# A change to a kernel

A Trainium2 kernel in raw Bass. Each change is traced through the code before it is run; then its result is given, and at the end why.

## The inputs

From the reference program:

~~~python
kernel_name = 'mk_audio_tower_d4_tok_audfeat256_r4_5cafc8'
~~~

The reference program's inputs, by name, type and shape:

~~~text
x: float32 [16, 1536, 64]
L0_tok_ln_g: float32 [64]
L0_tok_ln_b: float32 [64]
L0_tok_Wq: float32 [64, 64]
L0_tok_bq: float32 [64]
L0_tok_Wk: float32 [64, 64]
L0_tok_bk: float32 [64]
L0_tok_Wv: float32 [64, 64]
L0_tok_bv: float32 [64]
L0_tok_Wo: float32 [64, 64]
L0_tok_bo: float32 [64]
L0_attn_alpha: float32 [1]
L0_attn_dyt_w: float32 [64]
L0_attn_dyt_b: float32 [64]
L0_attn_w_in: float32 [128, 64]
L0_attn_b_in: float32 [128]
L0_attn_w_q: float32 [1, 128]
L0_attn_b_q: float32 [1]
L0_attn_w_k: float32 [1, 128]
L0_attn_b_k: float32 [1]
L0_attn_A: float32 [16, 16]
L0_attn_Bp: float32 [1, 1, 16]
L0_attn_Cp: float32 [128, 16]
L0_attn_conv_w: float32 [128, 1, 4]
L0_attn_w_out: float32 [64, 128]
L0_attn_b_out: float32 [64]
L0_ffn_sW1: float32 [64, 64]
L0_ffn_sb1: float32 [64]
L0_ffn_sW2: float32 [64, 128]
L0_ffn_sb2: float32 [128]
L0_ffn_sW3: float32 [128, 64]
L0_ffn_sb3: float32 [64]
L0_ffn_eW1: float32 [4, 64, 128]
L0_ffn_eb1: float32 [4, 128]
L0_ffn_eW2: float32 [4, 128, 64]
L0_ffn_eb2: float32 [4, 64]
L0_ffn_eW3: float32 [4, 64, 64]
L0_ffn_eb3: float32 [4, 64]
L0_ffn_gW: float32 [64, 4]
L0_ffn_gb: float32 [4]
L1_attn_w_qkv: float32 [192, 64]
L1_attn_w_proj: float32 [64, 64]
L1_attn_b_proj: float32 [64]
L1_attn_temperature: float32 [1]
L1_ffn_gamma: float32 [64]
L1_ffn_beta: float32 [64]
L1_ffn_Wr: float32 [64, 8]
L1_ffn_br: float32 [8]
L1_ffn_W1: float32 [8, 64, 128]
L1_ffn_b1: float32 [8, 128]
L1_ffn_W2: float32 [8, 128, 64]
L1_ffn_b2: float32 [8, 64]
L2_attn_Wq: float32 [64, 64]
L2_attn_Wk: float32 [64, 64]
L2_attn_Wv: float32 [64, 64]
L2_ffn_ln1_w: float32 [64]
L2_ffn_ln2_w: float32 [64]
L2_ffn_wq: float32 [64, 64]
L2_ffn_wk: float32 [32, 64]
L2_ffn_wv: float32 [32, 64]
L2_ffn_wo: float32 [64, 64]
L2_ffn_router_w: float32 [8, 64]
L2_ffn_w1: float32 [8, 170, 64]
L2_ffn_w2: float32 [8, 64, 170]
L2_ffn_w3: float32 [8, 170, 64]
L3_attn_Wq: float32 [64, 64]
L3_attn_bq: float32 [64]
L3_attn_Wk: float32 [64, 64]
L3_attn_bk: float32 [64]
L3_attn_Wv: float32 [64, 64]
L3_attn_bv: float32 [64]
L3_attn_scale: float32 [1]
L3_ffn_gate_w: float32 [64, 16]
L3_ffn_gate_b: float32 [16]
L3_ffn_w1: float32 [16, 64, 128]
L3_ffn_b1: float32 [16, 128]
L3_ffn_w2: float32 [16, 128, 64]
L3_ffn_b2: float32 [16, 64]
L3_ffn_gamma: float32 [64]
L3_ffn_beta: float32 [64]
~~~

## The kernel

This version passes the check below. Parts that the changes do not touch are left out, as marked.

~~~python
from contextlib import ExitStack
import concourse.bass as bass
from concourse import mybir
F32 = mybir.dt.float32
BF16 = mybir.dt.bfloat16
U32 = mybir.dt.uint32
ALU = mybir.AluOpType
ACT = mybir.ActivationFunctionType
AX = mybir.AxisListType
P = 128
CLIPS, ROWS, DIM = 16, 1536, 64
TOK = ROWS // 3
NT = TOK // P
LANES = 2
TURNS = CLIPS // LANES
HEADS, HD = 8, 8
EPS = 1e-5
# ... lines 18 to 61 left out
    at, out = 0, {}
# ... lines 63 to 76 left out
    at, out = 0, []
# ... lines 78 to 83 left out
class Signal:
    def __init__(self, name, sem, known, noted):
        self.name, self.sem, self.known, self.noted, self.count = name, sem, known, noted, 0
    def inc(self, *event):
        self.count += 1
        self.noted[(self.name, event)] = self.count
        return self.sem, 1
    def at(self, *event):
        assert not self.known or (self.name, event) in self.known, (self.name, event)
        return self.sem, self.known.get((self.name, event), 1)
# ... lines 94 to 117 left out
    def filled(self, *key):
        slot, uses, _ = self.where(key)
        return self.filled_sems[slot], uses
# ... lines 121 to 128 left out
        self.pairs, self.single = pairs, single
# ... lines 130 to 132 left out
        self.place, self.last, self.at = {}, {}, 0
        uses, sums, at = [0] * self.count, [0] * self.count, 0
# ... lines 135 to 149 left out
        bank, self.at = self.next(self.at, width)
# ... lines 151 to 168 left out
def finish(eng, instruction, sig, *event):
    if isinstance(sig, Banks):
        instruction.then_inc(*sig.free(*event))
        eng.wait_ge(*sig.read(*event))
    else:
        instruction.then_inc(*sig.inc(*event))
        eng.wait_ge(sig.sem, sig.count)
def audio_tower(nc, x, wsplit, wwhole, wbias, skew, out, known, noted):
    ctx = ExitStack()
    with ctx:
        def sb(name, shape, dt=F32):
            return ctx.enter_context(nc.sbuf_tensor(name, shape, dt))
        def semaphore(name):
            return ctx.enter_context(nc.semaphore(name))
        turn_sems = []
        def turn_semaphore(name):
            turn_sems.append(semaphore(name))
            return turn_sems[-1]
        def signal(name):
            return Signal(name, turn_semaphore(name), known, noted)
# ... lines 189 to 191 left out
        pair = Halves("pair", pair_t, turned_t, [turn_semaphore(f"half{i}_filled") for i in range(7)],
                      [turn_semaphore(f"half{i}_freed") for i in range(7)], known, noted)
# ... lines 194 to 198 left out
        bias_p = sb("bias_p", [64, 3, 192], BF16)
# ... lines 200 to 209 left out
        identb = sb("identb", [P, P], BF16)
# ... lines 211 to 213 left out
        minus_half = sb("minus_half", [P, 12])
# ... lines 215 to 223 left out
        def W(name, rows=P, a=0, b=None):
            at, n = WHOLE_AT[name]
            if at >= KEPT:
                return lanes[0].arena[0:rows, at - KEPT:at - KEPT + n]
            return whole[0:rows, at + a:at + (n if b is None else b)]
# ... lines 229 to 233 left out
        class Lane:
            def __init__(self, n):
# ... lines 236 to 238 left out
                self.h, self.base, self.normed = [rows[:, 256 * k:256 * k + 256].rearrange("p (t d) -> p t d", t=NT)
                                                  for k in range(3)]
                self.small = rows[:, 768:1536].rearrange("p (a t e) -> p a t e", a=12, t=NT)
                self.stat = sb(f"stat_{n}", [P, 4, 12])
                self.xt0 = sb(f"xt0_{n}", [P, 3, 512], BF16)
                self.v64 = sb(f"v64_{n}", [P, NT, 65])
# ... lines 245 to 251 stand in the diff
                self.qs = part(0, 1024).rearrange("p (a c) -> p a c", a=2)
                self.ks = part(1024, 2048).rearrange("p (a c) -> p a c", a=4)
                self.v = part(4096, 2 * NT * 72).rearrange("p (s t h d) -> p s t h d", s=2, t=NT, h=8)
                self.hid = part(0, 4096).rearrange("p (a c) -> p a c", a=8)
# ... lines 256 to 265 stand in the diff
                self.xt = [self.xt0[:, :, :]] + [rows[:, 768 * k:768 * k + 768].bitcast(BF16).rearrange("p (a c) -> p a c", a=3)
                                                 for k in range(2)]
        prob_t = sb("prob_t", [P, 4096])
        lanes = [Lane(n) for n in range(LANES)]
# ... lines 270 to 274 left out
        y_t = lanes[0].arena[:, 4096:6144].rearrange("p (a c) -> p a c", a=2)
        mc_t = sb("mc_t", [P, 2, NT, P])
        q2_t = sb("q2_t", [P, 2, 512])
        prob = [prob_t[:, 1024 * k:1024 * k + 1024] for k in range(4)]
        o_t = sb("o_t", [P, 2, 512])
        recip16 = sb("recip16", [P, NT, 4])
# ... lines 281 to 286 stand in the diff
        staged = [semaphore("staged0"), semaphore("staged1")]
        placed = semaphore("placed")
        packed = [semaphore("packed0"), semaphore("packed1")]
        set_v = start_signal("set_v")
# ... lines 291 to 296 stand in the diff
        go = {e: semaphore(f"go_{e}") for e in ("pe", "act", "dve", "pool")}
        clip_loaded = [semaphore(f"clip_loaded{n}") for n in range(LANES)]
        def next_turn(eng, name):
# ... lines 300 to 314 stand in the diff
        prob_used = signal("prob_used")
        att_ready = signal("att_ready")
        act_req = signal("act_req")
        act_rsp = signal("act_rsp")
        pe_req = signal("pe_req")
        gates_ready = signal("gates_ready")
        hid_a = signal("hid_a")
        hid_p = signal("hid_p")
        hid_used = signal("hid_used")
        acc_copied = signal("acc_copied")
        out_ready = signal("out_ready")
# ... lines 326 to 337 left out
        ATT = {
            "tok": [(n, src, g) for n in range(LANES) for src in range(2) for g in range(2)],
# ... lines 340 to 342 left out
        PIECES = {
            "tok": [("q", 0), ("k", 0), ("v", 1), ("k", 1), ("v", 2)],
# ... lines 345 to 347 left out
        LATER = {"tok": 2, "l1": 1, "causal": 0}
        def strip(h):
            return slice(32 * h, 32 * h + 32)
        ORDER = {
            "tok": ("e0 m1 t e3 m2 e1 m3 m0 e2 w", "m1 m3 e2 o m0 w e0 e3 m2 e1", "s m1 m0 e3 e2 e0 e1 m3 w m2", "e0 m1 e2 m3 m0 e1 w e3 m2"),
# ... lines 353 to 363 left out
        def last(st, name, tile):
            return strips_in_turn(st, name, tile)[-1]
        def run_schedule(st, do):
            units = len(ATT[st])
            for step in range(4 * units + 8):
                if step % max(LATER[st], 1) == 0 and step // max(LATER[st], 1) < len(PIECES[st]) and "h" in do:
                    if LATER[st]:
                        do["h"](lanes[1], PIECES[st][step // LATER[st]])
# ... lines 372 to 380 left out
        def _(pe):
            for k in range(8):
                T = 1 << k
                n = min(T, TOPK - T)
                pe.wait_ge(*set_v.at("power", k))
                pe.matmul(pair_t[0][0:NST, 0:n], power_t[:, :], kern[:, 0:n], start=True, stop=True)
                pe.matmul(pair_t[1][0:NST, 0:NST], power_t[:, :], power[:, :], start=True, stop=True)
# ... lines 388 to 403 stand in the diff
            def project(st, L, what, src, w, tiles=2):
                ps = pair.take(pe, st, L.n, what)
                for j in range(tiles):
# ... lines 407 to 421 left out
            def piece(st, L, what):
# ... lines 423 to 425 left out
                src = {"q": 0, "k": what[1] + 1, "v": what[1]}[what[0]] if st == "tok" else 0
                wait_xt(st, L.n, src)
                if what[0] == "v":
                    values(st, L, what[1], dict(tok="t_v", l1="l1_v", causal="c_v")[st], 32 if st == "causal" else 64)
                elif st == "causal":
                    project(st, L, what, 0, [("c_" + what[0],), ("c_" + what[0] + "s",)])
                else:
                    w = ("t_" if st == "tok" else "l1_") + what[0]
                    project(st, L, what, src, [(w, 128 * g, 128 * g + 128) for g in range(2)])
            def attention(st):
                units = ATT[st]
                def qk(i):
                    n, src, g = units[i]
                    L = lanes[n]
                    return L.qs[:, g, :], L.ks[:, g if st != "tok" else 2 * src + g, :]
# ... lines 441 to 461 left out
                def turn_maxima(i):
                    if st == "l1":
                        pe.wait_ge(*maxima_ready.at(st, i))
                    else:
                        pe.wait_ge(*pair.read(st, i, "m", 3, last(st, "m", 3)))
# ... lines 467 to 486 left out
                def weigh(i, jt):
                    n, src, g = units[i]
                    L = lanes[n]
                    pe.wait_ge(*pair.read(st, i, "e", jt, last(st, "e", jt)))
# ... lines 491 to 501 left out
                    mm.then_inc(*prob_used.inc(st, i, jt))
# ... lines 503 to 511 left out
                run_schedule(st, dict(h=lambda L, what: piece(st, L, what), m=scores, M=scores_diagonal, t=turn_maxima, e=shifted,
                                      E=shifted_diagonal, w=weigh, s=turn_outputs))
# ... lines 514 to 613 left out
            def ffn0(L):
# ... lines 615 to 649 left out
                pe.matmul(heads_t[L.half, :], f0_w3[:, 1, :], L.att[:, 1, :], start=False, stop=True).then_inc(*hid_used.inc(st, n, 0))
                yield
                out_rows(st, L)
            def ffn_relu(st, L, g, E, w1, w2, sel):
# ... lines 654 to 670 left out
                for a in range(E // 2):
# ... lines 672 to 678 left out
                    pe.matmul(heads_t[L.half, :], W(w2, P, e * 64 + 64, e * 64 + 128), L.hid[:, e % 8 + 1, :], start=False,
                              stop=e + 2 == E).then_inc(*hid_used.inc(st, n, a))
# ... lines 681 to 755 left out
            def ffn2(L):
# ... lines 757 to 778 left out
                for a in range(-(-NC2 // 2)):
                    two = range(2 * a, min(2 * a + 2, NC2))
# ... lines 781 to 784 left out
                    for c in two:
                        rows = cols(c).stop - cols(c).start
                        mm = pe.matmul(heads_t[L.half, :], f2_w2[0:rows, c, :], L.hid[0:rows, c % 8, :], start=c == 0, stop=c + 1 == NC2)
                        if c + 1 < two.stop:
                            yield
                    mm.then_inc(*hid_used.inc(st, n, a))
# ... lines 791 to 799 left out
            with pe.Fori(0, TURNS) as turn:
                for st in STAGES:
                    if st not in ATT:
                        in_turn([dict(sparse=sparse, ffn0=ffn0, l2=l2_attn, ffn2=ffn2, l3=l3_attn, ffn1=ffn1, ffn3=ffn3)[st](L)
                                 for L in lanes])
                    else:
                        in_turn([turn_all(st, L) for L in lanes])
                        attention(st)
                        in_turn([out_heads(st, L, {"tok": "t_wo", "l1": "l1_wo", "causal": "c_wo"}[st]) for L in lanes])
                next_turn(pe, "pe")
        @block.scalar
        def _(act):
            def copy(o, i, scale=1.0):
                return act.activation(o, i, ACT.Copy, scale=scale)
            act.wait_ge(loaded, 160)
            act.activation(sig_c[:, :], W("a_Cp"), ACT.Sigmoid).then_inc(*set_a.inc("c"))
            act.activation(sig_b[:, :], W("a_BpT", NST), ACT.Sigmoid).then_inc(*set_a.inc("b"))
            act.wait_ge(*set_v.at("sel"))
            copy(sel0[:, :, :].rearrange("p a (j d) -> p (a j) d", j=2), sel8s[:, 0:4].unsqueeze(2).broadcast_to([P, 4, 64]))
            copy(sel1[:, :, :], sel8s[:, :].unsqueeze(2).broadcast_to([P, 8, P]))
            copy(sel2[:, :, :], sel8s[:, :].unsqueeze(2).broadcast_to([P, 8, HID]))
# ... lines 821 to 831 stand in the diff
                    copy(L.xt[src][:, 0:2, :].rearrange("p a b -> p (a b)"), ps[:, 0:1024]).then_inc(*pair.free(st, L.n, "turn", src))
            def attention(st):
                units = ATT[st]
                def exponentials(i, jt, h):
# ... lines 836 to 843 left out
                def shift(i):
                    if st == "l1":
                        n, _, g = units[i]
                        S, mine = lanes[n].small, slice(4 * g, 4 * g + 4)
                        act.wait_ge(*act_req.at(st, i))
                        act.activation(S[:, 4:6, :, mine], S[:, 2:4, :, mine], ACT.Exp).then_inc(*act_rsp.inc(st, i))
# ... lines 850 to 854 left out
                for L in lanes[0:1 if LATER[st] else 2]:
# ... lines 856 to 858 left out
                for L in lanes:
                    act.wait_ge(*pair.filled(st, L.n, "at"))
                    copy(L.att[0:64, 0, :], pair.view(st, L.n, "at")[0:64, 0:512]).then_inc(*pair.free(st, L.n, "at"))
            def piece(st, L, what):
# ... lines 863 to 866 left out
                for g in range(2):
                    a = 2 * what[1] + g
                    if what[0] == "k":
                        o, bias, scale = L.ks[:, a, :], t_bks[:, g:g + 1] if st == "tok" else kone3[:, 0:1], 1.0
                    else:
                        o, bias, scale = L.qs[:, a, :], t_bqs[:, g:g + 1] if st == "tok" else 0.0, 0.125 if st == "tok" else l1_qscale[:, 0:1]
                    i = act.activation(o, ps[:, g * 512:(g + 1) * 512], ACT.Identity, bias=bias, scale=scale)
                i.then_inc(*pair.free(st, L.n, what))
            def sparse(L):
                st, n = "sparse", L.n
                act.wait_ge(*act_req.at(st, n, "tanh"))
                act.activation(L.normed[:, 0:NT, :], L.base[:, :, :], ACT.Tanh, scale=W("a_alpha")).then_inc(*act_rsp.inc(st, n, "tanh"))
# ... lines 879 to 885 left out
                i.then_inc(*act_rsp.inc(st, n, "soft"))
# ... lines 887 to 891 left out
            def small_exp(st, L, tag, o, i):
                act.wait_ge(*act_req.at(st, L.n, tag))
                act.activation(o, i, ACT.Exp).then_inc(*act_rsp.inc(st, L.n, tag))
# ... lines 895 to 899 left out
            def acc_out(st, L, last):
                act.wait_ge(*hid_used.at(st, L.n, last))
                copy(L.att[L.half, 2, :], heads_t[L.half, :]).then_inc(*acc_copied.inc(st, L.n))
# ... lines 903 to 989 left out
            def ffn2(L):
                st, n = "ffn2", L.n
                def first(c):
                    rows = min(P, 8 * HID - P * c)
                    act.wait_ge(*pair.filled(st, n, "h", c))
                    act.activation(L.hid[0:rows, c % 8, :], pair.view(st, n, "h", c)[0:rows, 0:512], ACT.Silu).then_inc(*hid_a.inc(st, n, c))
# ... lines 996 to 1013 left out
            with act.Fori(0, TURNS) as turn:
                for st in STAGES:
                    if st not in ATT:
                        in_turn([dict(sparse=sparse, ffn0=ffn0, ffn1=ffn1, l2=l2, ffn2=ffn2, l3=l3, ffn3=ffn3)[st](L)
                                 for L in lanes])
                    else:
                        in_turn([features(st, L, 3 if st == "tok" else 1) for L in lanes])
                        attention(st)
# ... lines 1022 to 1035 stand in the diff
                    in_turn([stage(st, L) for L in lanes])
# ... lines 1037 to 1043 stand in the diff
                sp.dma_start(rope[32 * h:32 * h + 16, :, :].rearrange("p a c -> p (a c)"), wwhole[0:16, at:at + 1024]).then_inc(loaded, 16)
                sp.dma_start(rope[32 * h + 16:32 * h + 32, :, :].rearrange("p a c -> p (a c)"), wwhole[96:112, at:at + 1024]).then_inc(loaded, 16)
            split0, packed0 = SPLIT_AT["t_v"][0], CHIP_AT["t_v"][0]
            for c in range(-(-CHIP_N // CHUNK)):
                a, b = c * CHUNK, min((c + 1) * CHUNK, CHIP_N)
                if c < 2:
                    for name in ("t_q", "t_k", "l1_q", "l1_k") if c == 0 else ("c_q", "c_k", "c_qs", "c_ks"):
                        o, i = CHIP_AT[name][0] - a, SPLIT_AT[name][0]
                        if c == 0:
                            heads = wsplit[:, i:i + 512].rearrange("p (g m j c) -> p g j m c", g=2, m=2, j=2)[:, :, :, :, 0:32]
                            for g in range(2):
                                for j in range(2):
                                    sp.dma_start(f_t[:, 0, o + 128 * g + 64 * j:o + 128 * g + 64 * j + 64].rearrange("p (m c) -> p m c", m=2),
                                                 heads[:, g, j, :, :]).then_inc(packed[0], 16)
                        else:
                            sp.dma_start(f_t[:, 1, o:o + 128].rearrange("p (h c) -> p h c", h=4),
                                         wsplit[:, i:i + 512].rearrange("p (h c) -> p h c", h=4)[:, :, 0:32]).then_inc(packed[1], 16)
                    if c == 1:
                        sp.dma_start(f_t[:, 1, packed0 - a:b - a], wsplit[:, split0:split0 + b - packed0]).then_inc(packed[1], 16)
                else:
                    sp.wait_ge(*set_v.at("free", c))
                    sp.dma_start(f_t[:, c % 2, 0:b - a], wsplit[:, split0 + a - packed0:split0 + b - packed0]).then_inc(staged[c % 2], 16)
            at, be = WHOLE_AT["f0_w3"][0], WHOLE_AT["f0_be2"][0]
            for j in range(2):
                sp.dma_start(f0_w3[64 * j:64 * j + 64, 0:2, :],
                             wwhole[0:64, at:at + 256].rearrange("p (a j d) -> p j a d", a=2, j=2)[:, j, :, :]).then_inc(placed, 16)
                sp.dma_start(f0_be2x[64 * j:64 * j + 64, :], wwhole[0:64, be:be + 4]).then_inc(placed, 16)
            sp.dma_start(f0_w3[:, 2, :], wwhole[:, at + 256:at + 320]).then_inc(placed, 16)
            at = WHOLE_AT["f2_w2"][0]
            for c, k, row, r, m in PIECES2:
                sp.dma_start(f2_w2[row:row + m, c, :], wwhole[r:r + m, at + 64 * k:at + 64 * k + 64]).then_inc(placed, 16)
            sp.wait_ge(*set_v.at("cleared"))
            for st, name, experts, step in (("ffn0", "f0_b3", 5, 8), ("ffn1", "f1_b2", 8, 8), ("ffn3", "f3_b2", 16, 16)):
                at, c = BIAS_AT[name][0], BIAS_COLS[st]
                for k in range(3):
                    sp.dma_start(bias_t[step * k:step * k + experts, c:c + 64],
                                 wbias[0:1, at:at + 64 * experts].rearrange("o (e d) -> (o e) d", d=64)).then_inc(placed, 16)
            sp.wait_ge(*set_v.at("kernels"))
            sp.dma_start(skew.rearrange("n (s t) -> n s t", t=SKEW), kern[:, :].unsqueeze(1).broadcast_to([NST, P, SKEW]))\
                .then_inc(skew_done, 16)
# ... lines 1084 to 1093 stand in the diff
                    sp.wait_ge(*out_ready.at(L.n))
                    sp.dma_start(clip_out[turn * LANES + L.n], L.h[:, :, :]).then_inc(stored, 16)
                sp.wait_ge(stored, 16 * LANES)
                sp.wait_ge(turn_done, 4)
                for s in turn_sems + [stored, turn_done]:
# ... lines 1099 to 1111 stand in the diff
            def step(i):
                finish(dve, i, v_step)
            def stride(i):
                i.then_inc(*v_step.inc())
                count = v_step.count
                yield
                dve.wait_ge(v_step.sem, count)
            def bcast(a, shape, axis=2):
                return a.unsqueeze(axis).broadcast_to(shape)
            QB, KB = WHOLE_AT["t_bq"][0] - KEPT, WHOLE_AT["t_bk"][0] + 4 - KEPT
# ... lines 1122 to 1127 stand in the diff
            start(dve.tensor_copy(power_t[:, :], W("a_AT", NST)))
            dve.wait_ge(*set_a.at("b"))
            start(dve.tensor_copy(kern[:, 0:1], sig_b[:, :]), "power", 0)
            for k in range(8):
# ... lines 1132 to 1139 left out
            for c in range(-(-CHIP_N // CHUNK)):
# ... lines 1141 to 1148 left out
                start(dve.tensor_tensor(y, f, p1, ALU.subtract), *(("free", c + 2) if c + 2 < -(-CHIP_N // CHUNK) else ()))
                start(dve.tensor_copy(p2, y))
                start(dve.tensor_tensor(w_ca[0:64, a:b], y[0:64], p2[0:64], ALU.subtract))
# ... lines 1152 to 1154 left out
            for i in (
                dve.tensor_copy(identb[:, :], W("ident")),
# ... lines 1157 to 1163 left out
            ):
                i.then_inc(*set_v.inc("const", set_v.count))
            for L in lanes:
                dve.memset(L.gp[:, :, :], 0.0).then_inc(*set_v.inc("const", set_v.count))
                dve.memset(L.v64[:, :, 64:65], 1.0).then_inc(*set_v.inc("const", set_v.count))
            dve.wait_ge(set_v.sem, set_v.count)
            start(dve.tensor_reduce(kone3[:, 0:3], W("ident").rearrange("p (h c) -> p c h", h=4)[:, MAX_ROW:MAX_ROW + 3, :], AX.X, ALU.add))
            for h in range(4):
                r, m = strip(h), h % 2
                start(dve.tensor_scalar(t_bqs[r, :], lanes[0].arena[r, QB + m:QB + 4:2], 0.125, None, ALU.mult))
                start(dve.tensor_scalar(t_bks[r, :], lanes[0].arena[r, KB + m:KB + 4:2], kone3[r, 0:1], None, ALU.add))
# ... lines 1175 to 1177 left out
            dve.wait_ge(placed, 16 * (5 + len(PIECES2) + 9))
            for j in range(2):
                start(dve.tensor_copy(f0_be2[64 * j:64 * j + 64, :], f0_be2x[64 * j:64 * j + 64, j:4:2]))
            left = y_t[0:64, 0, 0:192]
# ... lines 1182 to 1190 stand in the diff
                    step(dve.tensor_scalar(L.stat[:, 1, 0:T], L.stat[:, 0, 0:T], 1.0 / DIM, None, ALU.mult))
                    step(dve.tensor_tensor(L.cent[:, 0:T, :], src, bcast(L.stat[:, 1, 0:T], [P, T, 64]), ALU.subtract))
                    src = L.cent[:, 0:T, :]
                step(dve.tensor_tensor(L.sq[:, 0:T, :], src, src, ALU.mult))
                step(dve.tensor_reduce(L.stat[:, 0, 0:T], L.sq[:, 0:T, :], AX.X, ALU.add))
                dve.tensor_scalar(L.stat[:, 2, 0:T], L.stat[:, 0, 0:T], 1.0 / DIM, eps, ALU.mult, ALU.add)\
                    .then_inc(*var_ready.inc(st, L.n, tag))
                yield
                dve.wait_ge(*rstd_ready.at(st, L.n, tag))
                step(dve.tensor_tensor(dst, src, bcast(L.stat[:, 3, 0:T], [P, T, 64]), ALU.mult))
                if gamma is not None:
# ... lines 1202 to 1209 stand in the diff
                dve.tensor_tensor(L.parts[:, 0:T, 5, :], L.cent[:, 0:T, :], L.parts[:, 0:T, 2, :], ALU.subtract)\
                    .then_inc(*parts_ready.inc(st, L.n))
            def turned(st, L, src=0):
                dve.wait_ge(*pair.filled(st, L.n, "turn", src))
                ps = pair.view(st, L.n, "turn", src)[:].bitcast(BF16)
                dve.tensor_copy(L.xt[src][:, 2, :], ps[:, 1024:1536]).then_inc(*pair.free(st, L.n, "turn", src))
            def values8(st, L, src, s, bias):
# ... lines 1217 to 1221 left out
                finish(dve, ins, pair, st, L.n, "v", s)
                dve.nop().then_inc(*v_ready.inc(st, L.n, src))
            def own_scores(st, L):
# ... lines 1225 to 1227 left out
                step(dve.tensor_copy(prod[:, 0:256], ps[:, 0:256]))
                finish(dve, dve.tensor_tensor(prod[:, 0:256], ps[:, 512:768], prod[:, 0:256], ALU.mult), pair, st, L.n, "own")
                step(dve.tensor_reduce(S[:, 7, :, 0:8], prod[:, 0:256].rearrange("p (t h c) -> p t h c", t=NT, h=8), AX.X, ALU.add))
                step(dve.tensor_scalar(S[:, 1, :, 0:8], S[:, 7, :, 0:8], l1_qscale[:, 0:1], None, ALU.mult))
                step(dve.tensor_scalar(S[:, 0, :, 0:8], S[:, 1, :, 0:8], l1_diag[:, 0:1], None, ALU.add))
            def attention(st):
                units = ATT[st]
                def maxima(i, it, h):
# ... lines 1236 to 1241 left out
                    if st == "l1" and it == NT - 1 and h == last(st, "m", it):
                        n, _, g = units[i]
                        S, mine = lanes[n].small, slice(4 * g, 4 * g + 4)
# ... lines 1245 to 1247 left out
                        finish(dve, dve.scalar_tensor_tensor(out=neg, in0=S[:, 0, :, mine], scalar=-1.0, in1=neg, op0=ALU.mult, op1=ALU.min),
                               maxima_ready, st, i)
                        dve.tensor_tensor(S[:, 2:4, :, mine], S[:, 0:2, :, mine], neg.unsqueeze(1).broadcast_to([P, 2, NT, 4]), ALU.add)\
                            .then_inc(*act_req.inc(st, i))
                def shift(i):
                    n, src, g = units[i]
                    dve.wait_ge(*pair.filled(st, i, "t"))
                    if i >= 2:
                        dve.wait_ge(*pair.filled(st, i - 2, "e", 3, last(st, "e", 3)))
# ... lines 1257 to 1269 left out
                def normalise(i):
# ... lines 1271 to 1290 left out
                    if i + 1 == len(units) or units[i + 1][0] != n:
                        dve.nop().then_inc(*att_ready.inc(st, n))
# ... lines 1293 to 1305 left out
            def gating(st, L, E, bias=None, soft=False, renorm=False):
# ... lines 1307 to 1317 left out
                if soft:
# ... lines 1319 to 1325 left out
                    yield from stride(dve.tensor_tensor(S[:, 0, :, 0:E], S[:, 3, :, 0:E], S[:, 1, :, 2:3].broadcast_to([P, NT, E]), ALU.mult))
# ... lines 1327 to 1333 left out
                if renorm:
# ... lines 1335 to 1337 left out
                    yield from stride(dve.tensor_tensor(S[:, 7, :, 0:2], S[:, 4, :, 0:2], S[:, 6, :, 1:2].broadcast_to([P, NT, 2]), ALU.mult))
                else:
                    finish(dve, dve.tensor_tensor(S[:, 6, :, 0:1], S[:, 4, :, 1:2], S[:, 4, :, 0:1], ALU.subtract), act_req, st, n, "top")
# ... lines 1341 to 1346 left out
                for k in range(2):
                    yield from stride(dve.tensor_tensor(S[:, 8 + k, :, 0:E], number, S[:, 5, :, k:k + 1].broadcast_to([P, NT, E]), ALU.is_equal))
                    yield from stride(dve.tensor_tensor(S[:, 8 + k, :, 0:E], S[:, 8 + k, :, 0:E], S[:, 7, :, k:k + 1].broadcast_to([P, NT, E]), ALU.mult))
# ... lines 1350 to 1352 left out
            def gate_parts(st, L, E):
                J, first, left = (2 if E == 16 else 4), L.small[:, 8, :, 0:E], L.small[:, 9, :, 0:E]
                part = [L.gp[:, :, :].rearrange("p t (j k e) -> p t j k e", j=J, k=4)[:, :, :, k, 0:E] for k in range(3)]
                def wide(a):
                    return a.unsqueeze(2).broadcast_to([P, NT, J, E])
                yield from stride(dve.tensor_copy(part[0], wide(first)))
                yield from stride(dve.tensor_tensor(left, first, part[0][:, :, 0, :], ALU.subtract))
                yield from stride(dve.tensor_copy(part[1], wide(left)))
                dve.tensor_tensor(part[2], wide(left), part[1], ALU.subtract).then_inc(*gates_ready.inc(st, L.n))
            def weighted(st, L, a, hidden):
                dve.wait_ge(*pair.filled(st, L.n, "g", a))
                rows, n = hidden.shape[0], hidden.shape[1]
                dve.tensor_tensor(hidden, hidden, pair.view(st, L.n, "g", a)[0:rows, 0:n], ALU.mult).then_inc(*pair.free(st, L.n, "g", a))
            def ones(L, sources):
# ... lines 1367 to 1377 stand in the diff
                ones(L, 2)
            def sparse(L):
                st, n, S = "sparse", L.n, L.small
                yield from layernorm(st, L, "ln", L.h[:, :, :], NT, L.base[:, :, :])
# ... lines 1382 to 1387 stand in the diff
                split_tokens(st, L)
                yield
                turned(st, L)
                yield
# ... lines 1392 to 1395 left out
                finish(dve, dve.tensor_tensor(xp, ps, bcast(W("a_bin"), [P, NT, EXP], 1), ALU.add), pair, st, n, "xp")
                yield from stride(dve.tensor_tensor(xq, xp, xp, ALU.mult))
                yield from stride(dve.tensor_reduce(L.stat[:, 0, 0:NT], xq, AX.X, ALU.add))
                dve.tensor_scalar(L.stat[:, 2, 0:NT], L.stat[:, 0, 0:NT], 1e-24, None, ALU.max).then_inc(*var_ready.inc(st, n, "norm"))
                yield
                dve.wait_ge(*rstd_ready.at(st, n, "norm"))
                yield from stride(dve.tensor_tensor(xp, xp, bcast(L.stat[:, 3, 0:NT], [P, NT, EXP]), ALU.mult))
# ... lines 1403 to 1408 left out
                finish(dve, dve.tensor_tensor(diag, ident, S[:, 1, :, 0:1].broadcast_to([P, NT, P]), ALU.mult), pe_req, st, n, "kdiag")
                yield
                dve.wait_ge(*pair.filled(st, n, "kb"))
                finish(dve, dve.tensor_copy(L.att[:, 2, :], pair.view(st, n, "kb")[:, 0:512]), pair, st, n, "kb")
# ... lines 1413 to 1417 left out
                finish(dve, dve.tensor_scalar(S[:, 3, :, 0:1], S[:, 3, :, 0:1], -1.0, None, ALU.mult), act_req, st, n, "soft")
# ... lines 1419 to 1422 left out
                finish(dve, dve.tensor_copy(recip, S[:, 4, :, 1:2].broadcast_to([P, NT, P])), pe_req, st, n, "recip")
# ... lines 1424 to 1426 left out
                finish(dve, dve.tensor_scalar(imp, pair.view(st, n, "imp")[:, 0:512], 1.0 / TOK, None, ALU.mult), pair, st, n, "imp")
                step(dve.tensor_tensor(diag, imp.rearrange("p (t e) -> p t e", t=NT), ident, ALU.mult))
                step(dve.tensor_reduce(S[:, 5, :, 0:1], diag, AX.X, ALU.add))
                for t in range(NT):
                    step(dve.tensor_scalar(prod[:, 0:512], imp, S[:, 5, t, 0:1], 0.0, ALU.is_gt, ALU.add, accum_out=S[:, 6, t, 0:1]))
# ... lines 1432 to 1473 left out
                dve.nop().then_inc(*pe_req.inc(st, n, "xo"))
# ... lines 1475 to 1528 left out
            def l2(L):
# ... lines 1530 to 1537 left out
                for a in range(2):
                    dve.wait_ge(*pair.filled(st, n, "s", a))
                    ps = pair.view(st, n, "s", a)[:].rearrange("p (j c) -> p j c", j=2)
                    dve.tensor_reduce(S[:, 10, 2 * a:2 * a + 2, 0:1], ps, AX.X, ALU.max, negate=True).then_inc(*maxima_ready.inc(st, n, a))
# ... lines 1542 to 1570 left out
            def piece(st, L, what):
                if st == "causal" and what[0] == "v":
# ... lines 1573 to 1576 left out
                    dve.nop().then_inc(*v_ready.inc(st, L.n, 0))
# ... lines 1578 to 1625 left out
            def l3(L):
# ... lines 1627 to 1635 left out
                dve.nop().then_inc(*v_ready.inc(st, n, 0))
# ... lines 1637 to 1642 left out
                dve.nop().then_inc(*maxima_ready.inc(st, n))
# ... lines 1644 to 1683 left out
        at, n = WHOLE_AT[name]
# ... lines 1685 to 1687 left out
        at, n = WHOLE_AT[name]
# ... lines 1689 to 1726 left out
        for src in range(2):
# ... lines 1728 to 1767 left out
        at, n = SPLIT_AT[name]
# ... lines 1769 to 1816 left out
    at = BIAS_AT["f0_b3"][0]
# ... lines 1818 to 1820 left out
        at, n = BIAS_AT[name]
# ... lines 1822 to 1840 left out
~~~

## The check

Each version is built for the chip and then run in the instruction-level simulator with its race detector on. The run must end, and the outputs must be finite and agree with the reference within bounds. A version can fail by a data race, a semaphore race, a deadlock, NaN or inf, wrong values, a read of memory that it has not written, or a refusal by the build. The simulator fills memory that was never written with NaN and refuses most reads of bytes that still belong to an earlier tile.

## Change 1, to the kernel above

~~~diff
--- before.py
+++ after.py
@@ -245,7 +245,11 @@
                 self.heads_out = sb(f"heads_out_{n}", [P, NT, 64])
                 self.gp = sb(f"gp_{n}", [P, NT, P], BF16)
                 self.idx = sb(f"idx_{n}", [P, 4, 8], U32)
-                self.x = sb(f"x_{n}", [P, 12, 64])[:, :, :]
+                ahead = sb(f"ahead_{n}", [P, 2304])
+                self.ahead = ahead[:, :].bitcast(BF16).rearrange("p (s t c) -> p s t c", s=3, t=12)
+                self.ahead_sq = ahead[:, 0:768].rearrange("p (t d) -> p t d", t=12)
+                self.x = ahead[:, 768:1536].rearrange("p (t d) -> p t d", t=12)
+                self.ahead_stat = sb(f"ahead_stat_{n}", [P, 4, 12])
                 self.arena = sb(f"arena_{n}", [P, 6144])
                 def part(a, n, dt=F32):
                     return self.arena[:, a:a + n] if dt == F32 else self.arena[:, a:a + n].bitcast(dt)
@@ -256,10 +260,9 @@
                 self.att = part(4096, 2048).rearrange("p (a c) -> p a c", a=4)
                 self.gt = part(5632, 256, BF16)
                 self.half = slice(64 * n, 64 * n + 64)
-                self.parts = part(0, 2304, BF16).rearrange("p (t a d) -> p t a d", t=12, a=6)
-                self.normed12 = part(3072, 768).rearrange("p (t d) -> p t d", t=12)
-                self.sq = part(4864, 768).rearrange("p (t d) -> p t d", t=12)
-                self.cent = part(4096, 768).rearrange("p (t d) -> p t d", t=12)
+                self.parts = part(0, 768, BF16).rearrange("p (t a d) -> p t a d", t=NT, a=6)
+                self.sq = part(4864, 256).rearrange("p (t d) -> p t d", t=NT)
+                self.cent = part(4096, 256).rearrange("p (t d) -> p t d", t=NT)
                 self.v16 = part(4096, NT * 68).rearrange("p (t h d) -> p t h d", t=NT, h=4)
                 self.m3 = part(5120, NT * 65).rearrange("p (t d) -> p t d", t=NT)
                 self.perm = prob_t[:, 1024 * n:1024 * n + NT * 160].rearrange("p (t r) -> p t r", t=NT)
@@ -281,6 +284,7 @@
         prod = sb("prod", [P, 1024])
         red = sb("red", [P, 2, 64])
         bias_t = prod[0:64, 0:192]
+        ahead_left = prod[:, 192:960].rearrange("p (t d) -> p t d", t=12)
         def start_signal(name):
             return Signal(name, semaphore(name), known, noted)
         loaded = semaphore("loaded")
@@ -291,6 +295,7 @@
         set_a = start_signal("set_a")
         set_t = start_signal("set_t")
         skew_done = semaphore("skew_done")
+        first_ahead = start_signal("first_ahead")
         scan_loaded = semaphore("scan_loaded")
         stored = semaphore("stored")
         turn_done = semaphore("turn_done")
@@ -300,15 +305,16 @@
             eng.nop().then_inc(turn_done, 1)
             eng.wait_ge(go[name], 1)
             eng.sem_clear(go[name])
-        clip_read = signal("clip_read")
         v_step = signal("v_step")
         a_step = signal("a_step")
         p_step = signal("p_step")
+        first_step = start_signal("first_step")
         var_ready = signal("var_ready")
         rstd_ready = signal("rstd_ready")
         part1_ready = signal("part1_ready")
         part1_copied = signal("part1_copied")
         parts_ready = signal("parts_ready")
+        ahead_ready = signal("ahead_ready")
         roped = signal("roped")
         v_ready = signal("v_ready")
         maxima_ready = signal("maxima_ready")
@@ -388,16 +394,19 @@
                 pe.matmul(pair_t[2][0:NST, 0:NST], power[:, :], power_t[:, :], start=True, stop=True).then_inc(*set_t.inc("power", k))
             pe.wait_ge(*set_v.at("all"))
             pe.wait_ge(scan_loaded, 16)
+            for L in lanes:
+                pe.wait_ge(*first_ahead.at(L.n))
             def turn_features(st, L, src):
                 n = L.n
-                pe.wait_ge(*part1_copied.at(st, n))
-                pe.wait_ge(*parts_ready.at(st, n))
+                if st != "tok":
+                    pe.wait_ge(*part1_copied.at(st, n))
+                    pe.wait_ge(*parts_ready.at(st, n))
                 ps = pair.take(pe, st, n, "turn", src)[:].bitcast(BF16)
                 for s in range(3):
                     for t in range(NT):
-                        mm = pe.transpose(ps[:, s * 512 + t * P:s * 512 + (t + 1) * P],
-                                          L.parts[:, src * NT + t, 2 * s:2 * s + 2, :].rearrange("p a d -> p (a d)"),
-                                          identb[:, :])
+                        two = L.ahead[:, s, src * NT + t, :] if st == "tok" else \
+                            L.parts[:, t, 2 * s:2 * s + 2, :].rearrange("p a d -> p (a d)")
+                        mm = pe.transpose(ps[:, s * 512 + t * P:s * 512 + (t + 1) * P], two, identb[:, :])
                 mm.then_inc(*pair.fill(st, n, "turn", src))
             def wait_xt(st, n, src):
                 pe.wait_ge(*pair.read(st, n, "turn", src))
@@ -821,11 +830,11 @@
             copy(sel3[:, :, :], sel16s[:, :].unsqueeze(2).broadcast_to([P, 16, P])).then_inc(*set_a.inc("sel"))
             act.wait_ge(*set_v.at("all"))
             def features(st, L, srcs=1):
-                act.wait_ge(*part1_ready.at(st, L.n))
-                T = srcs * NT
-                act.activation(L.parts[:, 0:T, 1:5:3, :], L.parts[:, 0:T, 0:1, :].broadcast_to([P, T, 2, 64]), ACT.Copy)\
-                    .then_inc(*part1_copied.inc(st, L.n))
-                yield
+                if st != "tok":
+                    act.wait_ge(*part1_ready.at(st, L.n))
+                    act.activation(L.parts[:, :, 1:5:3, :], L.parts[:, :, 0:1, :].broadcast_to([P, NT, 2, 64]), ACT.Copy)\
+                        .then_inc(*part1_copied.inc(st, L.n))
+                    yield
                 for src in range(srcs):
                     act.wait_ge(*pair.filled(st, L.n, "turn", src))
                     ps = pair.view(st, L.n, "turn", src)[:].bitcast(BF16)
@@ -1022,14 +1031,55 @@
                 next_turn(act, "act")
         @block.gpsimd
         def _(pool):
-            def rstd(st, L, tag, T):
+            def rstd(st, L, tag):
                 pool.wait_ge(*var_ready.at(st, L.n, tag))
-                pool.tensor_tensor(L.stat[:, 3, 0:T], L.stat[:, 2, 0:T], minus_half[:, 0:T], ALU.pow)\
+                pool.tensor_tensor(L.stat[:, 3, 0:NT], L.stat[:, 2, 0:NT], minus_half[:, 0:NT], ALU.pow)\
                     .then_inc(*rstd_ready.inc(st, L.n, tag))
+            def next_clip(L, taken, last):
+                x, sq, stat = L.x, L.ahead_sq, L.ahead_stat
+                def step(i):
+                    finish(pool, i, taken)
+                def wide(k):
+                    return stat[:, k, :].unsqueeze(2).broadcast_to([P, 12, 64])
+                def row(name):
+                    return W(name).unsqueeze(1).broadcast_to([P, 12, 64])
+                def token_sums(src):
+                    step(pool.tensor_tensor(sq[:, :, 0:32], src[:, :, 0:32], src[:, :, 32:64], ALU.add))
+                    for m in (16, 8, 4, 2):
+                        step(pool.tensor_tensor(sq[:, :, 0:m], sq[:, :, 0:m], sq[:, :, m:2 * m], ALU.add))
+                    step(pool.tensor_tensor(stat[:, 0, :].unsqueeze(2), sq[:, :, 0:1], sq[:, :, 1:2], ALU.add))
+                token_sums(x)
+                step(pool.tensor_scalar(stat[:, 1, :], stat[:, 0, :], 1.0 / DIM, None, ALU.mult))
+                step(pool.tensor_tensor(x, x, wide(1), ALU.subtract))
+                step(pool.tensor_tensor(sq, x, x, ALU.mult))
+                token_sums(sq)
+                step(pool.tensor_scalar(stat[:, 2, :], stat[:, 0, :], 1.0 / DIM, EPS, ALU.mult, ALU.add))
+                step(pool.tensor_tensor(stat[:, 3, :], stat[:, 2, :], minus_half[:, :], ALU.pow))
+                step(pool.tensor_tensor(x, x, wide(3), ALU.mult))
+                step(pool.tensor_tensor(x, x, row("t_g"), ALU.mult))
+                step(pool.tensor_tensor(x, x, row("t_b"), ALU.add))
+                pairs = [L.ahead[:, s, :, :].rearrange("p t (a d) -> p t a d", a=2) for s in range(3)]
+                for a in range(2):
+                    step(pool.tensor_copy(pairs[0][:, :, a, :], x))
+                step(pool.tensor_copy(pairs[2][:, :, 0, :], x))
+                step(pool.tensor_tensor(ahead_left, x, pairs[0][:, :, 0, :], ALU.subtract))
+                for a in range(2):
+                    step(pool.tensor_copy(pairs[1][:, :, a, :], ahead_left))
+                finish(pool, pool.tensor_tensor(pairs[2][:, :, 1, :], ahead_left, pairs[1][:, :, 0, :], ALU.subtract), last, L.n)
+            pool.wait_ge(loaded, 160)
+            pool.wait_ge(*set_v.at("half"))
+            for L in lanes:
+                pool.wait_ge(clip_loaded[L.n], 16)
+                next_clip(L, first_step, first_ahead)
             def stage(st, L):
+                if st == "tok":
+                    pool.wait_ge(*pair.filled(st, L.n, "turn", 2))
+                    pool.wait_ge(clip_loaded[L.n], 16)
+                    next_clip(L, p_step, ahead_ready)
+                    return
                 for tag in {"sparse": ["ln", "norm"], "causal": ["ln", "rms"], "ffn2": ["rms"], "ffn1": ["ln", "ln2"],
                             "ffn3": ["ln", "ln2"]}.get(st, ["ln"]):
-                    rstd(st, L, tag, 12 if st == "tok" else NT)
+                    rstd(st, L, tag)
                     yield
             with pool.Fori(0, TURNS) as turn:
                 for st in STAGES:
@@ -1037,7 +1087,10 @@
                 next_turn(pool, "pool")
         @block.sync
         def _(sp):
+            clip_in = x.rearrange("b (t p) d -> b p t d", p=P)
             sp.dma_start(whole[:, :], wwhole[:, 0:KEPT]).then_inc(loaded, 16)
+            for L in lanes:
+                sp.dma_start(L.x, clip_in[L.n]).then_inc(clip_loaded[L.n], 16)
             sp.dma_start(lanes[0].arena[:, 0:LOADED - KEPT], wwhole[:, KEPT:LOADED]).then_inc(loaded, 16)
             at = WHOLE_AT["cos"][0]
             for h in range(4):
@@ -1084,10 +1137,10 @@
             sp.wait_ge(skew_done, 16)
             sp.dma_start(scan_t[:, :, :], skew[:, 0:P * (SKEW - 1)].rearrange("n (s t) -> s n t", t=SKEW - 1)[:, :, 0:TOPK])\
                 .then_inc(scan_loaded, 16)
-            clip_in = x.rearrange("b (t p) d -> b p t d", p=P)
             clip_out = out.rearrange("b (t p) d -> b p t d", p=P)
-            def load(turn):
+            def load_next(turn):
                 for L in lanes:
+                    sp.sem_clear(clip_loaded[L.n])
                     sp.dma_start(L.x, clip_in[turn * LANES + L.n]).then_inc(clip_loaded[L.n], 16)
             def store(turn):
                 for L in lanes:
@@ -1099,13 +1152,12 @@
                     sp.sem_clear(s)
                 for e in go.values():
                     sp.sem_inc(e, 1)
-            load(0)
+            for L in lanes:
+                sp.wait_ge(*first_ahead.at(L.n))
             with sp.Fori(0, TURNS - 1) as turn:
-                for L in lanes:
-                    sp.wait_ge(*clip_read.at(L.n))
-                    sp.sem_clear(clip_loaded[L.n])
-                load(turn + 1)
+                load_next(turn + 1)
                 store(turn)
+            load_next(0)
             store(TURNS - 1)
         @block.vector
         def _(dve):
@@ -1122,6 +1174,7 @@
             def start(i, *event):
                 finish(dve, i, set_v, *(event or ("step", set_v.count)))
             start(dve.memset(bias_t, 0.0), "cleared")
+            start(dve.memset(minus_half[:, :], -0.5), "half")
             dve.wait_ge(loaded, 160)
             start(dve.memset(kern[:, :], 0.0))
             start(dve.tensor_copy(power[:, :], W("a_A", NST)))
@@ -1182,9 +1235,8 @@
             start(dve.tensor_copy(bias_p[:, 0, :], bias_t))
             start(dve.tensor_tensor(left, bias_t, bias_p[:, 0, :], ALU.subtract))
             start(dve.tensor_copy(bias_p[:, 1, :], left))
-            start(dve.tensor_tensor(bias_p[:, 2, :], left, bias_p[:, 1, :], ALU.subtract))
             dve.wait_ge(*set_a.at("sel"))
-            start(dve.memset(minus_half[:, :], -0.5), "all")
+            start(dve.tensor_tensor(bias_p[:, 2, :], left, bias_p[:, 1, :], ALU.subtract), "all")
             def layernorm(st, L, tag, src, T, dst, gamma=None, beta=None, eps=EPS, centre=True):
                 if centre:
                     step(dve.tensor_reduce(L.stat[:, 0, 0:T], src, AX.X, ALU.add))
@@ -1202,8 +1254,8 @@
                     step(dve.tensor_tensor(dst, dst, bcast(gamma, [P, T, 64], 1), ALU.mult))
                 if beta is not None:
                     step(dve.tensor_tensor(dst, dst, bcast(beta, [P, T, 64], 1), ALU.add))
-            def split_tokens(st, L, T=NT):
-                x32 = L.normed12 if T == 12 else L.normed[:, :, :]
+            def split_tokens(st, L):
+                T, x32 = NT, L.normed[:, :, :]
                 finish(dve, dve.tensor_copy(L.parts[:, 0:T, 0, :], x32), part1_ready, st, L.n)
                 step(dve.tensor_tensor(L.cent[:, 0:T, :], x32, L.parts[:, 0:T, 0, :], ALU.subtract))
                 step(dve.tensor_copy(L.parts[:, 0:T, 2:4, :], bcast(L.cent[:, 0:T, :], [P, T, 2, 64])))
@@ -1367,11 +1419,6 @@
                 step(dve.memset(L.v[:, 0:sources, :, :, 8:9], 1.0))
             def tok(L):
                 n = L.n
-                dve.wait_ge(clip_loaded[n], 16)
-                yield from layernorm("tok", L, "ln", L.x, 12, L.normed12, W("t_g"), W("t_b"))
-                dve.nop().then_inc(*clip_read.inc(n))
-                split_tokens("tok", L, 12)
-                yield
                 for src in range(3):
                     turned("tok", L, src)
                 yield
@@ -1382,6 +1429,8 @@
                 finish(dve, dve.tensor_tensor(L.h[:, :, :], L.h[:, :, :], L.base[:, :, :], ALU.add), act_req, st, n, "tanh")
                 yield
                 dve.wait_ge(*act_rsp.at(st, n, "tanh"))
+                for other in lanes:
+                    dve.wait_ge(*ahead_ready.at(other.n))
                 xn = L.normed[:, 0:NT, :]
                 yield from stride(dve.tensor_tensor(xn, xn, bcast(W("a_w"), [P, NT, 64], 1), ALU.mult))
                 yield from stride(dve.tensor_tensor(xn, xn, bcast(W("a_b"), [P, NT, 64], 1), ALU.add))
~~~

### Trace

1. The hunks in order.
- Lane: `x` was its own [P,12,64] tile. Now `ahead` is [P,2304] fp32, with views `ahead` (bf16, s/t/c), `ahead_sq` = 0:768 and `x` = 768:1536, plus `ahead_stat`. `parts`, `sq` and `cent` shrink to NT tokens and `normed12` goes.
- `ahead_left` = prod[:,192:960].
- New signals `first_ahead` and `first_step` (start) and `ahead_ready` (turn); `clip_read` is removed.
- PE: waits `first_ahead`; for tok, transposes read `L.ahead`.
- ACT: `features` skips its part-1 copy for tok.
- Pool: `next_clip` runs once before the loop and once per turn in stage tok.
- SP: first clip loads move early; `load` becomes `load_next`, which clears `clip_loaded` and issues the DMAs; the loop changes.
- DVE: `minus_half` is set early under "half"; "all" moves to the `bias_p` write; the tok layernorm and split are gone; sparse waits `ahead_ready` for both lanes.

2. Layout of `ahead`. 2304 fp32 are 4608 bf16 = 3·12·128, so the view fits. Plane s=0 is bf16 0:1536 = fp32 0:768, the bytes of `ahead_sq`. Plane s=1 is bf16 1536:3072 = fp32 768:1536, exactly the bytes of `x`. Plane s=2 is fp32 1536:2304, which nothing else names. Two aliases need ordering: sq with plane 0, and x with plane 1.

3. Is the aliasing sound inside `next_clip`? The last `sq` read is in `token_sums(sq)`, which leaves its result in `stat`. `pairs[0]` is written afterwards. `x` is then read for `pairs[2][:, :, 0, :]` and `ahead_left`, and only then does `pairs[1]` overwrite it. The final subtract reads `ahead_left` and `pairs[1]`. Each instruction passes through `finish`, which waits on its own increment, so the Q7 cores warned about in the Trainium skill's GPSIMD engine reference are ordered too. This closes.

4. Are the values the old ones? The old slots were 0, 1 and 4 = high part, 2 and 3 = middle, 5 = remainder, giving pairs (hi,hi), (mid,mid), (hi,rest). The new pairs[0], pairs[1] and pairs[2] match. Folding 64→32→16→8→4→2→1 gives the sum: halves of 32, then m = 16, 8, 4, 2, then columns 0+1. In `sq[:, :, 0:m] + sq[:, :, m:2m]` the output is elementwise in place. The values are sound.

5. Start-up constants. The pool waits `loaded` 160: the whole load, the arena load and 8 rope loads make 10·16 = 160, and the clip loads count on `clip_loaded` instead. `minus_half` is written under "half", which the pool awaits before its pow. `W("t_g")` was read in every turn by the earlier code under the same name. `ahead_left` columns 192:960 are disjoint from `bias_t` columns 0:192. This closes.

6. First trip through SP. Before the loop:
`for L in lanes: sp.wait_ge(*first_ahead.at(L.n))`
At that point the pool has written clips 0 and 1 as bf16 planes in lanes 0 and 1, plane 1 lying over `x`. Then with turn=0:
`load_next(turn + 1)` → `sp.sem_clear(clip_loaded[L.n])`, `sp.dma_start(L.x, clip_in[turn * LANES + L.n])`.
The DMA writes clips 2 and 3 into fp32 768:1536 of each lane.

Who still needs those bytes? In turn 0 PE runs, for src 0..2 and s 0..2,
`two = L.ahead[:, s, src * NT + t, :]`
and s=1 reads fp32 768:1536. The question is whether some wait puts the DMA after those transposes.

7. Following the waits. PE also starts after `first_ahead`, the same event that releases SP. The transposes signal `pair.fill(st, n, "turn", src)`. The pool waits `pair.filled(st, L.n, "turn", 2)` before it overwrites the planes, so the pool is ordered behind PE. SP has no such wait. All of `load_next` is printed, and it holds only the clear and the DMA. The old loop had `sp.wait_ge(*clip_read.at(L.n))` in this place, and it is removed. Before its turn-0 transposes PE does not wait on `clip_loaded` or on anything SP does after `first_ahead`. The DMA write to plane 1 and the PE read of plane 1 are therefore unordered in turn 0, for both lanes. If the DMA lands first, the PE transposes raw fp32 bits of the next clip as bf16.

8. A middle trip, SP turn=3. `store(2)` ends with `sp.sem_inc(e, 1)` for each go, releasing PE into turn 3. SP goes straight into `load_next(4)`, writing `L.x` while PE transposes the planes the pool made in turn 2. It is the same overlap. After the loop `load_next(0)` follows `store(6)` directly, so the last turn has it too. It recurs in every turn.

9. The semaphore next to it. In turn 0 `clip_loaded[n]` stands at 16 from the early load. The pool waits `filled ... 2` and then `pool.wait_ge(clip_loaded[L.n], 16)`. SP clears after `first_ahead`. Nothing orders that clear before the pool's wait, so the old 16 could satisfy it. This is a second fault, a semaphore race. It is reached later, because the pool's wait stands behind 36 transposes of the lane (3 src × 3 s × NT=4), while the conflicting memory accesses begin at PE's s=1 transposes of src 0.

10. `prod` in the turn. The pool writes prod[:,192:960] for both lanes during tok. DVE waits `ahead_ready` for both lanes after tanh in sparse, before the printed uses of `prod` there. Whether tok attention touches `prod` is in left-out lines, so nothing is claimed.

11. Turn signals. `ahead_ready` and `p_step` are in `turn_sems`, reset when `turn_done` reaches 4; `first_step` and `first_ahead` are start signals, never reset, and used only before the loop. The counts restart correctly. For deadlock: the pool's tok work needs PE's fill of src 2 and SP's load, neither of which needs the pool within that turn. DVE's wait on both lanes needs only the pool, whose tok stage precedes its sparse `rstd`. No cycle appears in the printed lines.

12. Weighing. The unordered DMA write of `L.x` against the PE reads of plane 1 of `L.ahead` exists on every schedule and is met first, at the first turn's transposes. The `clip_loaded` clear against the pool's wait is also unordered but comes later. Wrong values would follow only where no detector stops the run. The forecast is a data race on `ahead`, columns 768:1536.

Verdict before the run: it fails with a data race (chance of passing: 3 in 100).

### Result

The version failed with a data race.

~~~text
RaceCondition: Single-core race (core 0)
READ(ahead_0) without proper synchronization with prior op WRITE(ahead_0) that updates clip_loaded0 to 16, but this READ only waited on clip_loaded0 >= 0 since its last clear or decrement (16 increments before that are not counted). The prior op is SDMA packets on HWDGE queue of SP (qSPDynamicHW) engines 0,1,2,3,4,5,6,7,8,9,10,11,12,13,14,15 (#82 on engine 0).
Prior Instruction I-4835 :  SP DMACopy out=[dt.float32@ahead_0_set+768:[[2304, 128], [64, 12], [1, 64]], R64[SP_bcreg0_lo:SP_bcreg0_hi]] in=[dt.float32@in_x_set:R[SP_tmp_4833][[64, 128], [8192, 12], [1, 64]], R64[SP_bcreg0_lo:SP_bcreg0_hi]] queue=qSPDynamicHW mode=Copy oob_is_err=True cce_op=AluOpType.bypass single_packet=False ant_dge_precooked=True  update:S[clip_loaded0]+=16
Current Instruction I-97 :  PE Matmult out=[dt.bfloat16@pair0_set+512:[[2048, 128], [1, 128]]] in=[dt.bfloat16@identb_set:[[128, 128], [1, 128]], dt.bfloat16@ahead_0_set+1536:[[4608, 128], [1, 128]]] start_tensor_calc=True stop_tensor_calc=True is_transpose=True tile_size=(128, 128) tile_position=(0, 0) 
~~~

## Trying a fix

Steps 6 to 8 found it: I-4835 is the DMA in `load_next` onto `ahead_0` from fp32 768, and I-97 is PE's transpose from bf16 1536, the same bytes. SP needs a wait for PE's src 2 fill. Step 9's stale 16 in `clip_loaded` needs an ordered clear too.

~~~diff
--- before.py
+++ after.py
@@ -301,5 +301,5 @@
         turn_done = semaphore("turn_done")
         go = {e: semaphore(f"go_{e}") for e in ("pe", "act", "dve", "pool")}
-        clip_loaded = [semaphore(f"clip_loaded{n}") for n in range(LANES)]
+        clip_loaded = [turn_semaphore(f"clip_loaded{n}") for n in range(LANES)]
         def next_turn(eng, name):
             eng.nop().then_inc(turn_done, 1)
@@ -1072,4 +1072,6 @@
                 pool.wait_ge(clip_loaded[L.n], 16)
                 next_clip(L, first_step, first_ahead)
+            pool.wait_ge(go["pool"], 1)
+            pool.sem_clear(go["pool"])
             def stage(st, L):
                 if st == "tok":
@@ -1141,5 +1143,5 @@
             def load_next(turn):
                 for L in lanes:
-                    sp.sem_clear(clip_loaded[L.n])
+                    sp.wait_ge(*pair.filled("tok", L.n, "turn", 2))
                     sp.dma_start(L.x, clip_in[turn * LANES + L.n]).then_inc(clip_loaded[L.n], 16)
             def store(turn):
@@ -1155,4 +1157,6 @@
             for L in lanes:
                 sp.wait_ge(*first_ahead.at(L.n))
+                sp.sem_clear(clip_loaded[L.n])
+            sp.sem_inc(go["pool"], 1)
             with sp.Fori(0, TURNS - 1) as turn:
                 load_next(turn + 1)
~~~

Each reload now follows its lane's last transpose. The start-up 16 is cleared before `go_pool` lets the pool into turn 0; later counts are cleared with `turn_sems`, after the pool's `turn_done` and before the next `go`. No semaphore is added, and SP's new wait needs only PE, so no cycle appears. The main risk is a use of `prod` by tok attention in left-out lines, which could race with `ahead_left`. Chance of passing: 80 in 100.

The patched version passed the check.

The run confirms that the build and the simulator's race detector accept the patched version, which was not run on a chip. The patch cures both unordered pairs, but no run tested the `clip_loaded` hunks alone. It gives up the pool's free entry into turn 0, now held for SP's start-up clears. "SP's new wait needs only PE" is too strong: PE first calls `pair.take`, in left-out lines, which likely waits for halves freed by ACT and DVE.

## Why change 1 failed

A DMA write needs a semaphore behind another engine's reads of the same bytes. The rule comes from the code and the message; the Trainium skill's overview calls unsynchronised concurrent access a real hazard. The removed `clip_read` wait had protected the load. The new wait suffices because, by the skill's TensorE page, matmuls complete in program order. A chip could feed the transposes raw fp32 bits of the next clip.

The trace in hindsight. The forecast was right, by the real cause. Steps 6 and 7 decided it. The first result settles the DMA and PE pair on lane 0; the same overlap on lane 1 and in later turns was not run apart. Recount: 3 src × 3 s × 4 tiles is 36 transposes per lane, and 2 + 8 loads of 16 give 160. Step 9's second fault did not show in a run of its own; the patched version clears the start-up count before `go_pool` admits the pool to turn 0, and later counts in `store`. Step 10 left `prod` in tok attention open, in left-out lines; the pass reports no race there.

To carry over. When a DMA writes bytes that another engine reads, under the same name or an alias, find the order, direct or through other engines, that puts the DMA behind the last of those reads. When a "read" signal is removed, check that such an order still stands.
